# A change to a kernel

A Trainium2 kernel in raw Bass. Each change is traced through the code before it is run; then its result is given, and at the end why.

## The inputs

From the reference program:

~~~python
kernel_name = 'mk_xattn_seq_d2_seqx_r2_f9e0b3'
~~~

The reference program's inputs, by name, type and shape:

~~~text
x: float32 [64, 256, 512]
ctx_512: float32 [64, 256, 256]
L0_xattn_Wq: float32 [512, 512]
L0_xattn_bq: float32 [512]
L0_xattn_Wk: float32 [256, 512]
L0_xattn_bk: float32 [512]
L0_xattn_Wv: float32 [256, 512]
L0_xattn_bv: float32 [512]
L0_xattn_Wo: float32 [512, 512]
L0_xattn_bo: float32 [512]
L1_xattn_Wq: float32 [512, 512]
L1_xattn_bq: float32 [512]
L1_xattn_Wk: float32 [256, 512]
L1_xattn_bk: float32 [512]
L1_xattn_Wv: float32 [256, 512]
L1_xattn_bv: float32 [512]
L1_xattn_gamma: float32 [512]
L1_xattn_beta: float32 [512]
~~~

## The kernel

This version passes the check below. Parts that the changes do not touch are left out, as marked.

~~~python
import concourse.bass as bass
from concourse import mybir
from contextlib import ExitStack
P = 128
NSEQ, S, D, L = 64, 256, 512, 256
H = 512
PAIRS = NSEQ // 2
DT, LT, HT, ST = D // P, L // P, H // P, S // P
# ... lines 9 to 17 stand in the diff
SC_FRONT = ["S0a", "S0b"]
class Ring:
    def __init__(self, front, body):
        self.front, self.body = front, body
        self.last = [n for n in body if n not in front or n in ("G2", "G3")]
# ... lines 23 to 26 left out
    def number(self, name, i, last=False):
        if i is None:
            return self.index(name, i, last)
        return i * len(self.body) + (len(self.front) + self.index(name, i, last))
    def bank(self, name, i, last=False):
        return self.index(name, i, last) % 2
TP, PJ, SC, OT = (Ring(TP_FRONT, TP_BODY), Ring(PJ_FRONT, PJ_BODY), Ring(SC_FRONT, SC_BODY),
                  Ring([], OT_BODY))
def build(nc, x, ctxt, Wq0, bq0, Wk0, Wv0, bv0, Wo0, bo0, Wq1, Wk1, bk1, Wv1, bv1, gamma, beta, out):
# ... lines 36 to 38 left out
    c_v = ctxt.rearrange("(n s) (p q) d -> n p s (q d)", s=2, q=ST)
    o_v = out.rearrange("(n s) (p q) d -> n p s (q d)", s=2, q=ST)
    with ExitStack() as stack:
        def sb(name, shape, dt=f32):
            return stack.enter_context(nc.sbuf_tensor(name, shape, dt))
        def split(name, shape):
            return [sb(name + "_hi", shape, f32r), sb(name + "_lo", shape, f32r)]
        def sem(name):
            return stack.enter_context(nc.semaphore(name))
        ident = sb("ident", [P, P])
        A0 = split("A0", [P, DT, L])
# ... lines 50 to 57 stand in the diff
        bv1_b = sb("bv1_b", [P, D])
        gamma_b = sb("gamma_b", [P, D])
        beta_b = sb("beta_b", [P, D])
        bcol = sb("bcol", [P, 3, HT])
        half = sb("half", [P, 2 * ST])
        X = sb("X", [P, 2 * ST, D])
        R = [sb(f"R{n}", [P, 2 * ST, D]) for n in range(2)]
        Y = sb("Y", [P, 2 * ST, D])
        C = sb("C", [P, 2 * ST, L])
# ... lines 67 to 71 left out
        E0 = sb("E0", [P, 2 * ST, S])
        PT = split("PT", [P, 2, ST, S])
        PcT = split("PcT", [P, 2, LT, S])
        yT = split("yT", [P, 2, DT, S])
# ... lines 76 to 85 stand in the diff
        ve, rstd, nmu, nmr = (sb(n, [P, 4]) for n in ("ve", "rstd", "nmu", "nmr"))
        bank = [stack.enter_context(nc.psum_tensor(f"bank{n}", [P, 512], f32)) for n in range(8)]
        tp_bank, pj_bank, sc_bank, ot_bank = bank[0:2], bank[2:4], bank[4:6], bank[6:8]
        w_in = [sem(f"w_in{n}") for n in range(7)]
        b_in = sem("b_in")
        const_set = sem("const_set")
        su_full = sem("su_full")
        su_act, su_dve = sem("su_act"), sem("su_dve")
        x_in, c_in, y_out = sem("x_in"), sem("c_in"), sem("y_out")
        tp_full, tp_hi, tp_free = sem("tp_full"), sem("tp_hi"), sem("tp_free")
        pj_full, pj_hi, pj_free = sem("pj_full"), sem("pj_hi"), sem("pj_free")
        sc_full, sc_free = sem("sc_full"), sem("sc_free")
        ot_full, ot_free = sem("ot_full"), sem("ot_free")
        neg_max = sem("neg_max")
        rz1_set = sem("rz1_set")
# ... lines 101 to 108 stand in the diff
        Y_mul = sem("Y_mul")
# ... lines 110 to 122 stand in the diff
        block = stack.enter_context(nc.Block())
        def fp(ap):
            return ap.bitcast(f32)
        @block.sync
        def _(sp):
            def rows(a):
                return a.rearrange("(t p) n -> p t n", p=P)
            sp.dma_start(WqN, rows(Wq0)).then_inc(w_in[0], 16)
# ... lines 131 to 142 stand in the diff
                first = isinstance(n, int) and n == 1
                sp.wait_ge(tp_full, TP.number("cT1", None if first else n - 2) + 1)
                sp.wait_ge(Cs_set, n)
                sp.dma_start(C[:, :, :].rearrange("p (s q) l -> p s (q l)", s=2), c_v[n]).then_inc(c_in, 16)
                sp.wait_ge(R_set, n)
                sp.dma_start(X[:, :, :].rearrange("p (s q) d -> p s (q d)", s=2), x_v[n]).then_inc(x_in, 16)
            def store(i):
# ... lines 150 to 167 stand in the diff
                for n, s in enumerate(src):
                    last = nc.tensor.transpose(dst[:, n * P:(n + 1) * P], s, ident[:, :])
                return last
            pe.wait_ge(const_set, 2)
            pe.wait_ge(w_in[0], 16)
            for h in range(HT):
                transposes(bank[h], [WqN[:, d, h::HT] for d in range(DT)]).then_inc(su_full, 1)
            pe.wait_ge(w_in[1], 16)
            for h in range(0, HT, 2):
                transposes(bank[4 + h // 2], [WkN[:, l, k::HT] for k in (h, h + 1)
                                              for l in range(LT)]).then_inc(su_full, 1)
            pe.wait_ge(w_in[2], 16)
            for h in range(0, HT, 2):
                transposes(bank[6 + h // 2], [WvN[:, l, k::HT] for k in (h, h + 1)
                                              for l in range(LT)]).then_inc(su_full, 1)
            pe.wait_ge(su_act, 4)
            pe.wait_ge(su_dve, 3)
# ... lines 185 to 191 left out
            pe.wait_ge(b_in, 7 * 16)
# ... lines 193 to 208 left out
            pe.wait_ge(su_dve, 10)
            pe.wait_ge(w_in[4], 16)
            for h in range(HT):
                transposes(bank[h], [WqN[:, d, h::HT] for d in range(DT)]).then_inc(su_full, 1)
            pe.wait_ge(w_in[5], 16)
            for h in range(0, HT, 2):
                transposes(bank[4 + h // 2], [WkN[:, l, k::HT] for k in (h, h + 1)
                                              for l in range(LT)]).then_inc(su_full, 1)
            pe.wait_ge(su_act, 11)
            pe.wait_ge(su_dve, 12)
# ... lines 219 to 221 left out
                                            start=(h == 0), stop=(h == HT - 1))
            last.then_inc(su_full, 1)
            for d in range(DT):
                for h in range(HT):
# ... lines 226 to 232 stand in the diff
                    pe.wait_ge(free, k - 1)
            def tp(name, i, last, src):
                take(TP, name, i, last, tp_free)
                transposes(tp_bank[TP.bank(name, i, last)], src).then_inc(tp_full, 1)
            def tp_ready(name, i, last):
                pe.wait_ge(tp_free, TP.number(name, i, last) + 1)
            def pj_ready(name, i, last):
                pe.wait_ge(pj_free, PJ.number(name, i, last) + 1)
            def cT_(l, i):
                tp(f"cT{l}", i, False, [C[:, r, l * P:(l + 1) * P] for r in range(4)])
            def xT_(d, i):
                tp(f"xT{d}", i, False, [X[:, r, d * P:(d + 1) * P] for r in range(4)])
            def u_(l, i):
                take(PJ, f"u{l}", i, False, pj_free)
                product(pj_bank[PJ.bank(f"u{l}", i)][:, :], lambda a, t: A0[a][:, t, l * P:(l + 1) * P],
                        lambda b, t: xT[b][:, t, :], DT).then_inc(pj_full, 1)
            def G_(d, i, last):
                take(PJ, f"G{d}", i, last, pj_free)
                product(pj_bank[PJ.bank(f"G{d}", i, last)][:, :],
                        lambda a, t: A1T[a][:, t, d * P:(d + 1) * P],
                        lambda b, t: cT[b][:, t, :], LT).then_inc(pj_full, 1)
# ... lines 254 to 269 left out
            def Pc_(s, i, last, par):
                name = "P" + "ab"[s]
                tp_ready("PT" + "ab"[s], i, last)
                if s == 0:
                    pe.wait_ge(Cs_set, i + 1)
                take(PJ, name, i, last, pj_free)
                for l in range(LT):
                    done = product(pj_bank[PJ.bank(name, i, last)][:, l * S:(l + 1) * S],
                                   lambda a, t: Cs[par][a][:, 2 * s + t, l * P:(l + 1) * P],
                                   lambda b, t: PT[b][:, s, t, :], ST)
                done.then_inc(pj_full, 1)
            def out_(r, i, last):
                s, q = divmod(r, ST)
                if q == 0:
                    pj_ready("P" + "ab"[s], i, last)
                take(OT, f"out{r}", i, last, ot_free)
                product(ot_bank[OT.bank(f"out{r}", i)][:, :], lambda a, t: PcT[a][:, s, t, q * P:(q + 1) * P],
                        lambda b, t: Bv[b][:, t, :], LT).then_inc(ot_full, 1)
            def yT_(s, n, i, last):
                pe.wait_ge(ot_free, OT.number(f"out{2 * s + 1}", i, last) + 1)
                tp(f"yT{'ab'[s]}{n}", i, last, [R_(i, last)[:, 2 * s + q, d * P:(d + 1) * P]
                                                for d in (2 * n, 2 * n + 1) for q in range(ST)])
            def S1_(s, i, last):
# ... lines 293 to 297 left out
                for m in range(ST):
                    c = s * S + m * P
                    done = product(sc_bank[SC.bank(name, i, last)][:, m * S:(m + 1) * S],
                                   lambda a, t: G[a][:, t, c:c + P],
                                   lambda b, t: yT[b][:, s, t, :], DT)
                done.then_inc(sc_full, 1)
            def wc_(s, i, last, par):
                name = "w" + "ab"[s]
                pe.wait_ge(w_lo, 2 * i + (s + 1))
                take(PJ, name, i, last, pj_free)
                for l in range(LT):
                    done = product(pj_bank[PJ.bank(name, i, last)][:, l * S:(l + 1) * S],
                                   lambda a, t: Cs[par][a][:, 2 * s + t, l * P:(l + 1) * P],
                                   lambda b, t: w[b][:, s, t, :], ST)
# ... lines 312 to 332 stand in the diff
            pe.wait_ge(c_in, 16)
            cT_(0, None)
            cT_(1, None)
# ... lines 336 to 346 left out
            def body(i, par, last):
                R_now[0] = R[par]
                PT_(0, i, last)
# ... lines 350 to 398 stand in the diff
            body(1, 1, False)
            with pe.Fori(1, PAIRS // 2 - 1) as j:
                body(2 * j, 0, False)
                body(2 * j + 1, 1, False)
# ... lines 403 to 405 left out
        def _(act):
            def copy(dst, src, **kw):
                return nc.scalar.activation(dst, src, ACT.Copy, **kw)
            for n, v in enumerate((bq0, bv0, bk1)):
                act.dma_start(bcol[:, n, :], v.rearrange("(p t) -> p t", p=P)).then_inc(b_in, 16)
            for dst, v in ((c1_b, bo0), (bv1_b, bv1), (gamma_b, gamma), (beta_b, beta)):
                act.dma_start(dst[:, :], v.rearrange("(a n) -> a n", a=1).to_broadcast([P, D])
                              ).then_inc(b_in, 16)
            for h in range(HT):
                act.wait_ge(su_full, h + 1)
                copy(WqT[:, h, :], bank[h][:, :]).then_inc(su_act, 1)
            act.wait_ge(su_full, 10)
            for n in range(2):
                copy(A0[0][:, 2 * n:2 * n + 2, :], bank[n][:, :].rearrange("p (a b) -> p a b", a=2),
                     scale=SCALE).then_inc(su_act, 1)
            act.wait_ge(su_full, 12)
            copy(Bv[0][:, 0, :], bank[4][:, :])
            copy(Bv[0][:, 1, :], bank[5][:, :]).then_inc(su_act, 1)
            for h in range(HT):
                act.wait_ge(su_full, 14 + h)
                copy(WqT[:, h, :], bank[h][:, :]).then_inc(su_act, 1)
            act.wait_ge(w_in[6], 16)
            copy(V1[0][:, :, :], WvN).then_inc(su_act, 1)
# ... lines 429 to 438 stand in the diff
                src = pj_bank[PJ.bank(name, i, last)][:, :]
                if bias is None:
# ... lines 441 to 450 stand in the diff
                                                sc_bank[SC.bank(name, i, last)][:, q * S:(q + 1) * S],
                                                ACT.Exp, bias=nmax[:, r:r + 1], accum_out=Z[:, r:r + 1])
                done.then_inc(sc_free, 1)
            def w_(s, i):
                act.wait_ge(rz1_set, 2 * i + (s + 1))
                for m in range(ST):
                    r = 2 * s + m
# ... lines 458 to 473 stand in the diff
                    if not (isinstance(i, int) and i == 0):
                        act.wait_ge(y_out, 16 * i)
                nc.scalar.activation(Y[:, r, :], R[par][:, r, :], ACT.Identity, bias=nmr[:, r:r + 1],
                                     scale=rstd[:, r:r + 1]).then_inc(Y_set, 1)
            def context(i, par):
                act.wait_ge(c_in, 16 * i + 16)
                if not (isinstance(i, int) and i < 2):
                    act.wait_ge(pj_full, PJ.number("wb", i - 2) + 1)
                copy(Cs[par][0][:, :, :], C[:, :, :]).then_inc(Cs_hi, 1)
            def cT_(l, i):
                tp(f"cT{l}", i, False, cT[0][:, l, :])
            def xT_(d, i):
                tp(f"xT{d}", i, False, xT[0][:, d, :])
            def u_(l, i):
                pj(f"u{l}", i, False, uT[0][:, l, :], c0[:, l:l + 1])
            def G_(d, i, last):
# ... lines 490 to 497 stand in the diff
                xT_(d, None)
            u_(0, None)
# ... lines 500 to 549 stand in the diff
                body(2 * j, 0, False)
                body(2 * j + 1, 1, False)
            body(PAIRS - 2, 0, False)
            body(PAIRS - 1, 1, True)
            for r in range(4):
                normalise(r, PAIRS - 1, 1)
        @block.vector
        def _(dve):
# ... lines 558 to 563 stand in the diff
                nc.vector.tensor_copy(WkT[:, h:h + 2, :], bank[4 + h // 2][:, :].rearrange(
# ... lines 565 to 571 stand in the diff
                dve.wait_ge(su_full, 7 + h // 2)
                nc.vector.tensor_copy(WvT[:, h:h + 2, :], bank[6 + h // 2][:, :].rearrange(
                    "p (a b) -> p a b", a=2)).then_inc(su_dve, 1)
            for n in range(2):
                dve.wait_ge(su_act, 5 + n)
                nc.vector.scalar_tensor_tensor(
                    A0[1][:, 2 * n:2 * n + 2, :].rearrange("p a b -> p (a b)"), bank[n][:, :], SCALE,
                    fp(A0[0][:, 2 * n:2 * n + 2, :].rearrange("p a b -> p (a b)")),
                    ALU.mult, ALU.subtract).then_inc(su_dve, 1)
            dve.wait_ge(su_full, 11)
            nc.vector.tensor_scalar(c0[:, :], bank[2][:, 0:LT], SCALE, None, ALU.mult).then_inc(su_dve, 1)
            dve.wait_ge(su_act, 7)
            minus(Bv[1][:, 0, :], bank[4][:, :], Bv[0][:, 0, :])
            minus(Bv[1][:, 1, :], bank[5][:, :], Bv[0][:, 1, :]).then_inc(su_dve, 1)
            dve.wait_ge(su_full, 13)
            nc.vector.tensor_tensor(c1_b[:, :], bank[3][:, :], c1_b[:, :], ALU.add).then_inc(su_dve, 1)
            for h in range(0, HT, 2):
                dve.wait_ge(su_full, 18 + h // 2)
                nc.vector.tensor_copy(WkT[:, h:h + 2, :], bank[4 + h // 2][:, :].rearrange(
                    "p (a b) -> p a b", a=2)).then_inc(su_dve, 1)
            dve.wait_ge(su_act, 12)
            minus(V1[1][:, :, :], WvN, V1[0][:, :, :]).then_inc(su_dve, 1)
            for l in range(LT):
                dve.wait_ge(su_act, 13 + l)
                nc.vector.scalar_tensor_tensor(A1T[1][:, l, :], bank[6 + l][:, :], SCALE,
                                               fp(A1T[0][:, l, :]), ALU.mult, ALU.subtract
# ... lines 598 to 605 stand in the diff
            def pj(name, i, last, dst, hi, bias=None):
                dve.wait_ge(pj_hi, PJ.number(name, i, last) + 1)
                src = pj_bank[PJ.bank(name, i, last)][:, :]
                if bias is None:
                    minus(dst, src, hi).then_inc(pj_free, 1)
                else:
                    nc.vector.scalar_tensor_tensor(dst, src, bias, fp(hi), ALU.add, ALU.subtract
                                                   ).then_inc(pj_free, 1)
            def maxima(layer, s, i, last):
                name = f"S{layer}" + "ab"[s]
                dve.wait_ge(sc_full, SC.number(name, i, last) + 1)
                nmax = nmax0 if layer == 0 else nmax1
                nc.vector.tensor_reduce(nmax[:, 2 * s:2 * s + 2],
                                        sc_bank[SC.bank(name, i, last)][:, :].rearrange("p (a b) -> p a b", a=ST),
                                        AX.X, ALU.max, negate=True).then_inc(neg_max, 1)
            def cT_(l, i):
                tp(f"cT{l}", i, False, cT[1][:, l, :], cT[0][:, l, :])
            def xT_(d, i):
                tp(f"xT{d}", i, False, xT[1][:, d, :], xT[0][:, d, :])
            def u_(l, i):
                pj(f"u{l}", i, False, uT[1][:, l, :], uT[0][:, l, :], c0[:, l:l + 1])
            def G_(d, i, last):
# ... lines 628 to 633 stand in the diff
            def x1(r, i, last, par):
# ... lines 635 to 643 stand in the diff
                                               ).then_inc(ot_free, 1)
            def w_inv(s, i, last):
                dve.wait_ge(sc_free, SC.number("S1" + "ab"[s], i, last) + 1)
                nc.vector.reciprocal(rz1[:, 2 * s:2 * s + 2], Z1[:, 2 * s:2 * s + 2]).then_inc(rz1_set, 1)
            def w_(s, i):
                dve.wait_ge(w_hi, 2 * i + (s + 1))
                for m in range(ST):
                    r = 2 * s + m
                    done = nc.vector.scalar_tensor_tensor(w[1][:, s, m, :], E1[:, r, :], rz1[:, r:r + 1],
                                                          fp(w[0][:, s, m, :]), ALU.mult, ALU.subtract)
# ... lines 654 to 674 stand in the diff
                nc.vector.tensor_scalar(nmu[:, :], msum[:, :, 0], -0.5, None, ALU.mult).then_inc(mv_set, 1)
            for l in range(LT):
                cT_(l, None)
            for d in range(DT):
                xT_(d, None)
            u_(0, None)
            u_(1, None)
            G_(0, None, False)
# ... lines 683 to 736 stand in the diff
            pool.wait_ge(const_set, 1)
            nc.gpsimd.affine_select(out=ident[:, :], in_=ident[:, :], compare_op=ALU.not_equal, fill=1.0,
                                    base=0, pattern=[[-1, P]], channel_multiplier=1).then_inc(const_set, 1)
            def context(i, par):
                pool.wait_ge(Cs_hi, i + 1)
                nc.gpsimd.tensor_tensor(Cs[par][1][:, :, :], C[:, :, :], fp(Cs[par][0][:, :, :]),
                                        ALU.subtract).then_inc(Cs_set, 1)
            def residual(i, par, first=False):
                pool.wait_ge(tp_full, TP.number("xT3", None if first else i - 1) + 1)
                if not (isinstance(i, int) and i < 2):
                    pool.wait_ge(Y_set, 4 * i - 4)
# ... lines 748 to 758 stand in the diff
                pool.wait_ge(norm_step, i + 1)
                nc.gpsimd.tensor_tensor(nmr[:, :], nmu[:, :], rstd[:, :], ALU.mult).then_inc(norm_set, 1)
            def finish(i):
                for r in range(5):
                    if r < 4:
                        pool.wait_ge(Y_set, 4 * i + (r + 1))
                        nc.gpsimd.tensor_tensor(Y[:, r, :], Y[:, r, :], gamma_b[:, :], ALU.mult
                                                ).then_inc(Y_mul, 1)
                    if r > 0:
                        pool.wait_ge(Y_mul, 4 * i + r)
                        done = nc.gpsimd.tensor_tensor(Y[:, r - 1, :], Y[:, r - 1, :], beta_b[:, :], ALU.add)
                done.then_inc(Y_done, 1)
            def body(i, par, first=False):
# ... lines 772 to 782 stand in the diff
            with pool.Fori(1, PAIRS // 2 - 1) as j:
# ... lines 784 to 794 stand in the diff
def kernel(**inputs):
    import numpy as _np
    import concourse.bacc as _bacc
# ... lines 798 to 809 left out
~~~

## The check

Each version is built for the chip and then run in the instruction-level simulator with its race detector on. The run must end, and the outputs must be finite and agree with the reference within bounds. A version can fail by a data race, a semaphore race, a deadlock, NaN or inf, wrong values, a read of memory that it has not written, or a refusal by the build. The simulator fills memory that was never written with NaN and refuses most reads of bytes that still belong to an earlier tile.

## Change 1, to the kernel above

~~~diff
--- before.py
+++ after.py
@@ -9,9 +9,10 @@
 W = 2 * S
 SCALE = float(H) ** -0.5
 EPS = 1e-6
-TP_BODY = ["PTa", "PTb", "cT0", "cT1", "xT0", "xT1", "xT2", "xT3", "yTa0", "yTa1", "yTb0", "yTb1"]
+TP_BODY = ["PTa", "PTb", "cT0", "cT1", "xT0", "xT1", "xT2", "xT3", "yTa0", "yTa1", "yTb0", "yTb1",
+           "sa", "sb"]
 PJ_BODY = ["G2", "G3", "Pa", "Pb", "u0", "u1", "wa", "G0", "wb", "G1"]
-SC_BODY = ["S1a", "S1b", "S0a", "S0b", "sa", "sb"]
+SC_BODY = ["S1a", "S0a", "S1b", "S0b"]
 OT_BODY = ["out0", "out1", "out2", "out3", "pred0", "pred1", "pred2", "pred3"]
 TP_FRONT = ["cT0", "cT1", "xT0", "xT1", "xT2", "xT3"]
 PJ_FRONT = ["u0", "u1", "G0", "G1"]
@@ -50,8 +51,10 @@
         Bv = split("Bv", [P, LT, D])
         A1T = split("A1T", [P, LT, D])
         V1 = split("V1", [P, LT, D])
-        ones = sb("ones", [P, 2], f32r)
+        pick = sb("pick", [P, P], f32r)
+        pick_f = sb("pick_f", [P, P])
         ones_f = sb("ones_f", [P, P])
+        bvK = sb("bvK", [P, D], f32r)
         c0 = sb("c0", [P, LT])
         g1 = sb("g1", [P, DT])
         c1_b = sb("c1_b", [P, D])
@@ -76,10 +79,9 @@
         E1 = sb("E1", [P, 2 * ST, S])
         w = split("w", [P, 2, ST, S])
         wcT = split("wcT", [P, 2, LT, S])
-        sbv = sb("sbv", [P, 2, D])
+        srow = sb("srow", [P, 2, S], f32r)
         nmax0, Z0, rz0 = sb("nmax0", [P, 4]), sb("Z0", [P, 4]), sb("rz0", [P, 4])
         nmax1, Z1, rz1 = sb("nmax1", [P, 4]), sb("Z1", [P, 4]), sb("rz1", [P, 4])
-        s_sb = sb("s_sb", [P, 4])
         stats = sb("stats", [P, 4, 6])
         msum = sb("msum", [P, 4, 2])
         mdif, msq, vin = (sb(n, [P, 4]) for n in ("mdif", "msq", "vin"))
@@ -101,8 +103,6 @@
         w_hi, w_lo = sem("w_hi"), sem("w_lo")
         Cs_set = sem("Cs_set")
         R_set = sem("R_set")
-        sbv_set = sem("sbv_set")
-        R_sbv = sem("R_sbv")
         mv_set = sem("mv_set")
         norm_set = sem("norm_set")
         Y_set = sem("Y_set")
@@ -110,13 +110,14 @@
         Y_done = sem("Y_done")
         Cs_hi = sem("Cs_hi")
         norm_step = sem("norm_step")
-        dve_step = sem("dve_step")
+        rz0_set = sem("rz0_set")
+        ln_step = sem("ln_step")
         XS = X[:, :, :].rearrange("p a b -> p (a b)")
         WqN = R[0][:, :, :]
         WqT = R[1][:, :, :]
         WkN = E0[:, :, :].rearrange("p a b -> p (a b)").rearrange("p (t n) -> p t n", t=LT)
         WkT = E1[:, :, :]
-        WvN = sbv[:, :, :]
+        WvN = C[:, :, :].rearrange("p a b -> p (a b)").rearrange("p (t n) -> p t n", t=LT)
         WvT = XS[:, 0:HT * L].rearrange("p (t n) -> p t n", t=HT)
         WoN = Y[:, :, :]
         bvw = XS[:, HT * L:HT * L + HT * P].rearrange("p (t n) -> p t n", t=HT)
@@ -131,12 +132,13 @@
             sp.dma_start(WkN, rows(Wk0)).then_inc(w_in[1], 16)
             sp.dma_start(WvN, rows(Wv0)).then_inc(w_in[2], 16)
             sp.dma_start(WoN, Wo0.rearrange("(p t) n -> p t n", p=P)).then_inc(w_in[3], 16)
-            sp.dma_start(C[:, :, :].rearrange("p (s q) l -> p s (q l)", s=2), c_v[0]).then_inc(c_in, 16)
             sp.wait_ge(su_full, 6)
             sp.dma_start(WqN, rows(Wq1)).then_inc(w_in[4], 16)
             sp.dma_start(WkN, rows(Wk1)).then_inc(w_in[5], 16)
             sp.wait_ge(su_full, 8)
             sp.dma_start(WvN, rows(Wv1)).then_inc(w_in[6], 16)
+            sp.wait_ge(su_dve, 13)
+            sp.dma_start(C[:, :, :].rearrange("p (s q) l -> p s (q l)", s=2), c_v[0]).then_inc(c_in, 16)
             sp.wait_ge(su_full, 13)
             sp.dma_start(X[:, :, :].rearrange("p (s q) d -> p s (q d)", s=2), x_v[0]).then_inc(x_in, 16)
             def load(n):
@@ -150,18 +152,19 @@
                 sp.wait_ge(Y_done, i + 1)
                 sp.dma_start(o_v[i], Y[:, :, :].rearrange("p (s q) d -> p s (q d)", s=2)).then_inc(y_out, 16)
             load(1)
-            with sp.Fori(2, PAIRS) as n:
+            load(2)
+            with sp.Fori(3, PAIRS) as n:
                 load(n)
-                store(n - 2)
-            store(PAIRS - 2)
-            store(PAIRS - 1)
+                store(n - 3)
+            for n in range(PAIRS - 3, PAIRS):
+                store(n)
             sp.wait_ge(y_out, 16 * PAIRS)
         @block.tensor
         def _(pe):
-            def product(dst, stat, mov, k):
+            def product(dst, stat, mov, k, first=True):
                 for t in range(k):
                     for n, (a, b) in enumerate(((0, 0), (0, 1), (1, 0))):
-                        last = nc.tensor.matmul(dst, stat(a, t), mov(b, t), start=(t == 0 and n == 0),
+                        last = nc.tensor.matmul(dst, stat(a, t), mov(b, t), start=(first and t == 0 and n == 0),
                                                 stop=(t == k - 1 and n == 2))
                 return last
             def transposes(dst, src):
@@ -226,7 +229,7 @@
                     last = nc.tensor.matmul(bank[5][:, d:d + 1], WqT[:, h, d * P:(d + 1) * P],
                                             bcol[:, 2, h:h + 1], start=(h == 0), stop=(h == HT - 1))
             last.then_inc(su_full, 1)
-            pe.wait_ge(su_dve, 16)
+            pe.wait_ge(su_dve, 17)
             def take(ring, name, i, last, free):
                 k = ring.number(name, i, last)
                 if not (isinstance(k, int) and k < 2):
@@ -312,21 +315,23 @@
                 done.then_inc(pj_full, 1)
             def s_(s, i, last):
                 name = "s" + "ab"[s]
-                take(SC, name, i, last, sc_free)
-                for q in range(ST):
-                    for t in range(ST):
-                        for a in range(2):
-                            done = nc.tensor.matmul(sc_bank[SC.bank(name, i, last)][:, 2 * q:2 * q + 2],
-                                                    w[a][:, s, t, q * P:(q + 1) * P], ones[:, :],
-                                                    start=(t == 0 and a == 0), stop=(t == ST - 1 and a == 1))
-                done.then_inc(sc_full, 1)
+                take(TP, name, i, last, tp_free)
+                dst = tp_bank[TP.bank(name, i, last)][:, 0:S]
+                for t in range(ST):
+                    for b in range(2):
+                        done = nc.tensor.matmul(dst, pick[:, :], w[b][:, s, t, :], start=(t == 0 and b == 0),
+                                                stop=(t == ST - 1 and b == 1))
+                done.then_inc(tp_full, 1)
             def pred_(r, i, last):
                 s, q = divmod(r, ST)
                 if q == 0:
                     pj_ready("w" + "ab"[s], i, last)
+                    tp_ready("s" + "ab"[s], i, last)
                 take(OT, f"pred{r}", i, last, ot_free)
-                product(ot_bank[OT.bank(f"pred{r}", i)][:, :], lambda a, t: wcT[a][:, s, t, q * P:(q + 1) * P],
-                        lambda b, t: V1[b][:, t, :], LT).then_inc(ot_full, 1)
+                dst = ot_bank[OT.bank(f"pred{r}", i)][:, :]
+                nc.tensor.matmul(dst, srow[:, s, q * P:(q + 1) * P], bvK[:, :], start=True, stop=False)
+                product(dst, lambda a, t: wcT[a][:, s, t, q * P:(q + 1) * P],
+                        lambda b, t: V1[b][:, t, :], LT, first=False).then_inc(ot_full, 1)
             R_now = [None]
             def R_(i, last):
                 return R_now[0]
@@ -350,49 +355,42 @@
                 G_(2, i, last)
                 PT_(1, i, last)
                 G_(3, i, last)
-                Pc_(0, i, last, par)
                 if not last:
                     pe.wait_ge(c_in, 16 * i + 32)
                     cT_(0, i)
+                Pc_(0, i, last, par)
+                if not last:
+                    cT_(1, i)
                 Pc_(1, i, last, par)
                 if not last:
-                    cT_(1, i)
-                out_(0, i, last)
-                if not last:
                     pe.wait_ge(x_in, 16 * i + 32)
-                    xT_(0, i)
-                out_(1, i, last)
-                if not last:
-                    xT_(1, i)
-                out_(2, i, last)
-                if not last:
-                    xT_(2, i)
-                out_(3, i, last)
-                if not last:
-                    xT_(3, i)
+                for r in range(4):
+                    if not last:
+                        xT_(r, i)
+                    out_(r, i, last)
                 yT_(0, 0, i, last)
                 if not last:
                     tp_ready("xT3", i, last)
                     u_(0, i)
                 yT_(0, 1, i, last)
+                if not last:
+                    u_(1, i)
                 yT_(1, 0, i, last)
-                if not last:
-                    u_(1, i)
+                S1_(0, i, last)
                 yT_(1, 1, i, last)
-                S1_(0, i, last)
-                S1_(1, i, last)
                 if not last:
                     pj_ready("u1", i, last)
                     S0_(0, i)
+                S1_(1, i, last)
+                wc_(0, i, last, par)
+                if not last:
                     S0_(1, i)
-                wc_(0, i, last, par)
-                if not last:
                     G_(0, i, last)
                 s_(0, i, last)
                 wc_(1, i, last, par)
+                s_(1, i, last)
                 if not last:
                     G_(1, i, last)
-                s_(1, i, last)
                 for r in range(4):
                     pred_(r, i, last)
             body(0, 0, False)
@@ -429,10 +427,10 @@
             act.wait_ge(su_full, 20)
             for l in range(LT):
                 copy(A1T[0][:, l, :], bank[6 + l][:, :], scale=SCALE).then_inc(su_act, 1)
-            def tp(name, i, last, dst):
+            def tp(name, i, last, dst, cols=slice(0, 512)):
                 k = TP.number(name, i, last)
                 act.wait_ge(tp_full, k + 1)
-                copy(dst, tp_bank[TP.bank(name, i, last)][:, :]).then_inc(tp_hi, 1)
+                copy(dst, tp_bank[TP.bank(name, i, last)][:, cols]).then_inc(tp_hi, 1)
             def pj(name, i, last, dst, bias=None):
                 k = PJ.number(name, i, last)
                 act.wait_ge(pj_full, k + 1)
@@ -441,10 +439,10 @@
                     copy(dst, src).then_inc(pj_hi, 1)
                 else:
                     nc.scalar.activation(dst, src, ACT.Identity, bias=bias).then_inc(pj_hi, 1)
-            def exps(layer, s, i, last, count):
+            def exps(layer, s, i, last):
                 name = f"S{layer}" + "ab"[s]
                 E, Z, nmax = (E0, Z0, nmax0) if layer == 0 else (E1, Z1, nmax1)
-                act.wait_ge(neg_max, count)
+                act.wait_ge(neg_max, SC.number(name, i, last) + 1)
                 for q in range(ST):
                     r = 2 * s + q
                     done = nc.scalar.activation(E[:, r, :],
@@ -458,16 +456,7 @@
                     done = copy(w[0][:, s, m, :], E1[:, r, :], scale=rz1[:, r:r + 1])
                 done.then_inc(w_hi, 1)
             def s_(s, i, last):
-                name = "s" + "ab"[s]
-                act.wait_ge(sc_full, SC.number(name, i, last) + 1)
-                copy(s_sb[:, 2 * s:2 * s + 2], sc_bank[SC.bank(name, i, last)][:, 0:2 * ST:2]
-                     ).then_inc(sc_free, 1)
-                act.wait_ge(sc_free, SC.number(name, i, last) + 1)
-                for q in range(ST):
-                    r = 2 * s + q
-                    if not (isinstance(i, int) and i == 0 and r < 2):
-                        act.wait_ge(R_sbv, 4 * i + (r - 1))
-                    copy(sbv[:, q, :], bv1_b[:, :], scale=s_sb[:, r:r + 1]).then_inc(sbv_set, 1)
+                tp("s" + "ab"[s], i, last, srow[:, s, :], slice(0, S))
             def normalise(r, i, par):
                 if r == 0:
                     act.wait_ge(norm_set, i + 1)
@@ -490,8 +479,15 @@
                 pj(f"G{d}", i, last, G[0][:, d, :], g1[:, d:d + 1])
             def flat(t, s):
                 return t[:, s, :, :].rearrange("p a b -> p (a b)")
+            def yT_(s, n, i, last):
+                tp(f"yT{'ab'[s]}{n}", i, last, yT[0][:, s, 2 * n:2 * n + 2, :].rearrange("p a b -> p (a b)"))
+            act.wait_ge(b_in, 7 * 16)
+            for r in (0, 32):
+                copy(bvK[r:r + 1, :], bv1_b[r:r + 1, :])
+            copy(w[0][64:65, :, :, :].rearrange("p a b c -> p (a b c)")[:, 0:D], bv1_b[64:65, :]
+                 ).then_inc(su_act, 1)
             context(0, 0)
-            act.wait_ge(su_dve, 16)
+            act.wait_ge(su_dve, 17)
             for l in range(LT):
                 cT_(l, None)
             for d in range(DT):
@@ -500,50 +496,52 @@
             u_(1, None)
             G_(0, None, False)
             G_(1, None, False)
-            exps(0, 0, None, False, 1)
-            exps(0, 1, None, False, 2)
+            exps(0, 0, None, False)
+            exps(0, 1, None, False)
             def body(i, par, last, first=False):
-                nm = 4 * i + 2
                 tp("PTa", i, last, flat(PT[0], 0))
                 G_(2, i, last)
                 tp("PTb", i, last, flat(PT[0], 1))
-                if not last:
+                G_(3, i, last)
+                if not last:
+                    cT_(0, i)
+                pj("Pa", i, last, flat(PcT[0], 0))
+                if not last:
+                    cT_(1, i)
                     context(i + 1, 1 - par)
-                G_(3, i, last)
-                pj("Pa", i, last, flat(PcT[0], 0))
-                if not last:
-                    cT_(0, i)
                 pj("Pb", i, last, flat(PcT[0], 1))
                 if not last:
-                    cT_(1, i)
-                for r in range(4):
-                    if not last:
-                        xT_(r, i)
-                    if not first:
-                        normalise(r, i - 1, 1 - par)
-                tp("yTa0", i, last, yT[0][:, 0, 0:2, :].rearrange("p a b -> p (a b)"))
+                    for d in range(DT):
+                        xT_(d, i)
+                yT_(0, 0, i, last)
                 if not last:
                     u_(0, i)
-                tp("yTa1", i, last, yT[0][:, 0, 2:4, :].rearrange("p a b -> p (a b)"))
-                tp("yTb0", i, last, yT[0][:, 1, 0:2, :].rearrange("p a b -> p (a b)"))
+                yT_(0, 1, i, last)
+                if not first:
+                    normalise(0, i - 1, 1 - par)
+                    normalise(1, i - 1, 1 - par)
                 if not last:
                     u_(1, i)
-                tp("yTb1", i, last, yT[0][:, 1, 2:4, :].rearrange("p a b -> p (a b)"))
-                exps(1, 0, i, last, nm + 1)
+                yT_(1, 0, i, last)
+                if not first:
+                    normalise(2, i - 1, 1 - par)
+                    normalise(3, i - 1, 1 - par)
+                yT_(1, 1, i, last)
+                exps(1, 0, i, last)
                 w_(0, i)
-                exps(1, 1, i, last, nm + 2)
+                if not last:
+                    exps(0, 0, i, last)
+                exps(1, 1, i, last)
                 w_(1, i)
-                if not last:
-                    exps(0, 0, i, last, nm + 3)
                 pj("wa", i, last, flat(wcT[0], 0))
                 if not last:
-                    exps(0, 1, i, last, nm + 4)
+                    exps(0, 1, i, last)
                     G_(0, i, last)
                 s_(0, i, last)
                 pj("wb", i, last, flat(wcT[0], 1))
+                s_(1, i, last)
                 if not last:
                     G_(1, i, last)
-                s_(1, i, last)
             body(0, 0, False, True)
             body(1, 1, False)
             with act.Fori(1, PAIRS // 2 - 1) as j:
@@ -558,6 +556,8 @@
             def minus(dst, src, hi):
                 return nc.vector.tensor_tensor(dst, src, fp(hi), ALU.subtract)
             nc.vector.memset(half[:, :], -0.5)
+            nc.vector.memset(pick_f[:, :], 0.0)
+            nc.vector.memset(fp(bvK[:, :]), 0.0)
             nc.vector.memset(ones_f[:, :], 1.0).then_inc(su_dve, 1)
             for h in range(0, HT, 2):
                 dve.wait_ge(su_full, 5 + h // 2)
@@ -565,7 +565,9 @@
                     "p (a b) -> p a b", a=2)).then_inc(su_dve, 1)
             dve.wait_ge(b_in, 7 * 16)
             dve.wait_ge(su_dve, 1)
-            nc.vector.tensor_copy(ones[:, :], ones_f[:, 0:2])
+            nc.vector.tensor_copy(pick[:, :], pick_f[:, :])
+            for c in (0, 32, 64):
+                nc.vector.tensor_copy(pick[:, c:c + 1], ones_f[:, 0:1])
             for h in range(HT):
                 nc.vector.tensor_scalar(bvw[:, h, :], ones_f[:, :], bcol[:, 1, h:h + 1], None, ALU.mult)
             for h in range(0, HT, 2):
@@ -598,8 +600,11 @@
                                                ).then_inc(su_dve, 1)
             dve.wait_ge(su_full, 21)
             nc.vector.tensor_scalar(g1[:, :], bank[5][:, 0:DT], SCALE, None, ALU.mult).then_inc(su_dve, 1)
-            dve.wait_ge(su_dve, 16)
-            steps = [0]
+            dve.wait_ge(su_act, 15)
+            nc.vector.tensor_tensor(bvK[64:65, :], bv1_b[64:65, :],
+                                    fp(w[0][64:65, :, :, :].rearrange("p a b c -> p (a b c)")[:, 0:D]),
+                                    ALU.subtract).then_inc(su_dve, 1)
+            dve.wait_ge(su_dve, 17)
             def tp(name, i, last, dst, hi):
                 dve.wait_ge(tp_hi, TP.number(name, i, last) + 1)
                 minus(dst, tp_bank[TP.bank(name, i, last)][:, :], hi).then_inc(tp_free, 1)
@@ -628,6 +633,11 @@
                 pj(f"G{d}", i, last, G[1][:, d, :], G[0][:, d, :], g1[:, d:d + 1])
             def flat(t, s):
                 return t[:, s, :, :].rearrange("p a b -> p (a b)")
+            def s_(s, i, last):
+                name = "s" + "ab"[s]
+                dve.wait_ge(tp_hi, TP.number(name, i, last) + 1)
+                minus(srow[32:33, s, :], tp_bank[TP.bank(name, i, last)][32:33, 0:S], srow[32:33, s, :]
+                      ).then_inc(tp_free, 1)
             def yT_(s, n, i, last):
                 tp(f"yT{'ab'[s]}{n}", i, last, *[yT[a][:, s, 2 * n:2 * n + 2, :].rearrange(
                     "p a b -> p (a b)") for a in (1, 0)])
@@ -635,9 +645,9 @@
                 if r == 0:
                     sums = SC.number("S0b", None) if isinstance(i, int) and i == 0 else SC.number("S0b", i - 1)
                     dve.wait_ge(sc_free, sums + 1)
-                    nc.vector.reciprocal(rz0[:, :], Z0[:, :]).then_inc(dve_step, 1)
+                    nc.vector.reciprocal(rz0[:, :], Z0[:, :]).then_inc(rz0_set, 1)
                     dve.wait_ge(R_set, i + 1)
-                    dve.wait_ge(dve_step, 7 * i + 1)
+                    dve.wait_ge(rz0_set, i + 1)
                 dve.wait_ge(ot_full, OT.number(f"out{r}", i, last) + 1)
                 nc.vector.scalar_tensor_tensor(R[par][:, r, :], ot_bank[OT.bank(f"out{r}", i)][:, :],
                                                rz0[:, r:r + 1], R[par][:, r, :], ALU.mult, ALU.add
@@ -654,21 +664,22 @@
                 done.then_inc(w_lo, 1)
             def x2(r, i, last, par):
                 dve.wait_ge(ot_full, OT.number(f"pred{r}", i, last) + 1)
-                dve.wait_ge(R_sbv, 4 * i + (r + 1))
                 nc.vector.tensor_tensor(R[par][:, r, :], ot_bank[OT.bank(f"pred{r}", i)][:, :],
                                         R[par][:, r, :], ALU.add).then_inc(ot_free, 1)
-                dve.wait_ge(ot_free, OT.number(f"pred{r}", i, last) + 1)
-                nc.vector.bn_stats(stats[:, r, :], R[par][:, r, :]).then_inc(dve_step, 1)
+            def statistics(r, i, par):
+                if r == 0:
+                    dve.wait_ge(ot_free, 8 * i + 8)
+                nc.vector.bn_stats(stats[:, r, :], R[par][:, r, :]).then_inc(ln_step, 1)
             def variances(i):
-                dve.wait_ge(dve_step, 7 * i + 5)
+                dve.wait_ge(ln_step, 6 * i + 4)
                 nc.vector.tensor_tensor(msum[:, :, :], stats[:, :, 1:3], stats[:, :, 4:6], ALU.add)
                 nc.vector.tensor_tensor(mdif[:, :], stats[:, :, 1], stats[:, :, 4], ALU.subtract
-                                        ).then_inc(dve_step, 1)
-                dve.wait_ge(dve_step, 7 * i + 6)
+                                        ).then_inc(ln_step, 1)
+                dve.wait_ge(ln_step, 6 * i + 5)
                 nc.vector.scalar_tensor_tensor(msq[:, :], mdif[:, :], 0.25, mdif[:, :], ALU.mult, ALU.mult)
                 nc.vector.tensor_scalar(vin[:, :], msum[:, :, 1], 1.0 / D, EPS, ALU.mult, ALU.add
-                                        ).then_inc(dve_step, 1)
-                dve.wait_ge(dve_step, 7 * i + 7)
+                                        ).then_inc(ln_step, 1)
+                dve.wait_ge(ln_step, 6 * i + 6)
                 if not (isinstance(i, int) and i == 0):
                     dve.wait_ge(norm_set, i)
                 nc.vector.tensor_tensor(ve[:, :], vin[:, :], msq[:, :], ALU.add)
@@ -683,54 +694,62 @@
             G_(1, None, False)
             maxima(0, 0, None, False)
             maxima(0, 1, None, False)
-            def body(i, par, last):
+            def body(i, par, last, first=False):
                 tp("PTa", i, last, flat(PT[1], 0), flat(PT[0], 0))
                 G_(2, i, last)
                 tp("PTb", i, last, flat(PT[1], 1), flat(PT[0], 1))
                 G_(3, i, last)
+                if not last:
+                    cT_(0, i)
                 pj("Pa", i, last, flat(PcT[1], 0), flat(PcT[0], 0))
                 if not last:
-                    cT_(0, i)
+                    cT_(1, i)
                 pj("Pb", i, last, flat(PcT[1], 1), flat(PcT[0], 1))
-                if not last:
-                    cT_(1, i)
                 for r in range(4):
-                    x1(r, i, last, par)
+                    if not first:
+                        statistics(r, i - 1, 1 - par)
                     if not last:
                         xT_(r, i)
+                    x1(r, i, last, par)
                 yT_(0, 0, i, last)
+                if not first:
+                    variances(i - 1)
                 if not last:
                     u_(0, i)
                 yT_(0, 1, i, last)
+                if not last:
+                    u_(1, i)
                 yT_(1, 0, i, last)
-                if not last:
-                    u_(1, i)
+                maxima(1, 0, i, last)
                 yT_(1, 1, i, last)
-                maxima(1, 0, i, last)
+                if not last:
+                    maxima(0, 0, i, last)
                 w_inv(0, i, last)
                 w_(0, i)
                 maxima(1, 1, i, last)
                 w_inv(1, i, last)
                 w_(1, i)
-                if not last:
-                    maxima(0, 0, i, last)
+                pj("wa", i, last, flat(wcT[1], 0), flat(wcT[0], 0))
+                if not last:
                     maxima(0, 1, i, last)
-                pj("wa", i, last, flat(wcT[1], 0), flat(wcT[0], 0))
-                if not last:
                     G_(0, i, last)
+                s_(0, i, last)
                 pj("wb", i, last, flat(wcT[1], 1), flat(wcT[0], 1))
+                s_(1, i, last)
                 if not last:
                     G_(1, i, last)
                 for r in range(4):
                     x2(r, i, last, par)
-                variances(i)
-            body(0, 0, False)
+            body(0, 0, False, True)
             body(1, 1, False)
             with dve.Fori(1, PAIRS // 2 - 1) as j:
                 body(2 * j, 0, False)
                 body(2 * j + 1, 1, False)
             body(PAIRS - 2, 0, False)
             body(PAIRS - 1, 1, True)
+            for r in range(4):
+                statistics(r, PAIRS - 1, 1)
+            variances(PAIRS - 1)
         @block.gpsimd
         def _(pool):
             nc.gpsimd.memset(ident[:, :], 0.0).then_inc(const_set, 1)
@@ -748,11 +767,6 @@
                 for r in range(4):
                     done = nc.gpsimd.tensor_tensor(R[par][:, r, :], X[:, r, :], c1_b[:, :], ALU.add)
                 done.then_inc(R_set, 1)
-            def add_sbv(i, par):
-                for r in range(4):
-                    pool.wait_ge(sbv_set, 4 * i + (r + 1))
-                    nc.gpsimd.tensor_tensor(R[par][:, r, :], R[par][:, r, :], sbv[:, r % 2, :], ALU.add
-                                            ).then_inc(R_sbv, 1)
             def scales(i):
                 pool.wait_ge(mv_set, i + 1)
                 nc.gpsimd.tensor_tensor(rstd[:, :], ve[:, :], half[:, :], ALU.pow).then_inc(norm_step, 1)
@@ -772,11 +786,11 @@
                 context(i + 1, 1 - par)
                 if not first:
                     scales(i - 1)
+                residual(i + 1, 1 - par)
+                if not first:
                     finish(i - 1)
-                residual(i + 1, 1 - par)
-                add_sbv(i, par)
             context(0, 0)
-            pool.wait_ge(su_dve, 16)
+            pool.wait_ge(su_dve, 10)
             residual(0, 0, True)
             body(0, 0, True)
             body(1, 1)
@@ -784,11 +798,9 @@
                 body(2 * j, 0)
                 body(2 * j + 1, 1)
             body(PAIRS - 2, 0)
-            scales(PAIRS - 2)
-            finish(PAIRS - 2)
-            add_sbv(PAIRS - 1, 1)
-            scales(PAIRS - 1)
-            finish(PAIRS - 1)
+            for i in (PAIRS - 2, PAIRS - 1):
+                scales(i)
+                finish(i)
 _INS = ["x", "ctx_512", "L0_xattn_Wq", "L0_xattn_bq", "L0_xattn_Wk", "L0_xattn_Wv", "L0_xattn_bv",
         "L0_xattn_Wo", "L0_xattn_bo", "L1_xattn_Wq", "L1_xattn_Wk", "L1_xattn_bk", "L1_xattn_Wv",
         "L1_xattn_bv", "L1_xattn_gamma", "L1_xattn_beta"]
~~~

### Trace

1. Hunks in diff order.
- Lists: `TP_BODY` gains sa, sb (14 names). `SC_BODY` becomes S1a, S0a, S1b, S0b (4 names).
- Buffers: `pick`, `pick_f`, `bvK`, `srow` enter. `ones`, `sbv`, `s_sb` leave.
- Semaphores: `rz0_set`, `ln_step` replace `dve_step`. `sbv_set`, `R_sbv` go.
- `WvN` moves onto C. The first C load moves behind `su_dve` 13, and stores lag three loads.
- PE: `product` gets `first`, the setup wait becomes 17, `s_` writes a TP bank, `pred_` adds a bias matmul, and the body is reordered.
- ACT: `exps` takes its count from the ring, `s_` is a `tp` copy, bvK rows are set, and `normalise` moves.
- DVE: pick/bvK setup, a new `s_`, and `statistics` and `variances` delayed by one pair.
- Pool: `add_sbv` goes, `residual` precedes `finish`, and the wait becomes 10.

2. Setup counts. su_dve: ones 1, WkT 2-3, WvT 4-5, A0 lo 6-7, c0 8, Bv 9, c1_b 10, WkT 11-12, V1 13, A1T 14-15, g1 16, bvK row 64 gives 17. su_act: 4, 6, 7, 11, 12, 14, then 15 for the w scratch. All waits on 17, 15, 13 and 10 match. Pool needs `c1_b`, complete at 10; writing R[0] over WqN is held by `tp_full` for the front xT3, which PE issues after its setup reads.

3. `WvN` on C is 4*256 = 1024 floats, viewed as 2 by 512. Wv1 lands after su_full 8, when the Wv0 transposes are done. C(0) is loaded after su_dve 13, the last WvN reader; ACT's V1 copy is before it through `dve.wait_ge(su_act, 12)`. Does ACT stop in `context(0, 0)` before giving DVE its 15? No: the su_act increment is issued before `context`. That circle is open.

4. bvK. DVE zeroes it before the su_dve 1 increment. ACT writes rows 0 and 32 after su_full 20, which follows PE waits on su_dve. Row 64 is bv minus the rounded bv in w[0], both inputs starting at partition 64, one quadrant. ACT overwrites w[0] only after its own wait for 17. Written bytes cover the whole tensor. The memset goes through an f32 view into an f32r matmul operand; the Trainium skill does not say whether a build check refuses that, so some risk stays.

5. `pick` is copied whole from zero, then columns 0, 32 and 64 are overwritten with no wait between two DVE writes. The skill's Vector engine page says the next op does not start until the pipe empties, yet warns only of stale same-engine reads. Here nothing is read from pick in between: sources are `pick_f` and `ones_f`, both complete at su_dve 1. The values would end as ones. Whether the detector objects to this write pair is the remaining doubt.

6. Arithmetic of the bias. `pick.T @ w` over t and both halves gives the column sum on rows 0, 32, 64 and zero elsewhere. ACT stores it rounded in all rows of srow; DVE turns row 32 into bank minus rounded value. With bvK rows hi, hi, lo, the matmul gives hi*hi + lo*hi + hi*lo, the same three-term scheme as `product`. Stationary is [128,128], moving [128,512], one bank. It has `start=True`; `product(..., first=False)` has no start and adds. Right.

7. TP ring: number is 14i+6+index and bank is index mod 2; 14 and 6 are even, so bank parity equals number parity. PE issue order: PTa, PTb, cT0, cT1, xT0-3, yTa0, yTa1, yTb0, yTb1, sa, sb. ACT and DVE use the same order. For i=0, sa is 18 and sb 19; PTa of i=1 is 20. In the last pair 8 names remain, even positions unchanged. Does srow get overwritten early? ACT waits tp_full of the next sa, which PE issues after the old preds.

8. SC ring: front 0, 1; pair i has S1a 4i+2, S0a 4i+3, S1b 4i+4, S0b 4i+5. PE, DVE maxima and ACT exps follow that order. neg_max takes one increment per item, so `SC.number + 1` is exact. Last pair: S1a 126, S1b 127, banks 0 and 1, following S0b 125 on bank 1. Sound.

9. Circle in the middle? PE S1b needs S1a freed: ACT exps(1,0) needs only DVE maxima(1,0). DVE then waits for S0a, which PE issues before S1b and which needs u1 and the old S0b. ACT w_(0) needs w_inv(0), reached after maxima(0,0). wa needs w_lo, given before maxima(1,1). S0b needs exps(0,0), which follows w_(0) on ACT. No cycle. G0 rewrites G after S1b in PE order. The cT buffer is rewritten after G3, its last reader.

10. PJ order on all three engines: G2, G3, Pa, Pb, u0, u1, wa, G0, wb, G1. It matches the list. ACT's `context(i+1)` ahead of Pb needs c_in 16i+32, held by Cs_set i+1 from the previous pool body, so it arrives.

11. Delayed norm. ln_step has 4+1+1 = 6 per pair; waits 6i+4, +5, +6 are exact. `statistics(0, i-1)` waits ot_free 8(i-1)+8, every pred of that pair. R[1-par] is rewritten by residual(i+1) only at Y_set 4i, after normalise(i-1). With `R_sbv` gone, does x2 read R after x1 is complete? x1's ot_free feeds PE yT, then tp_hi, on which DVE waits. Covered, and PE's yT reads with it.

12. Stores. normalise(0,1) needs y_out 16 from store(0), which follows load(3): that needs cT1 of pair 1, Cs_set 3 and R_set 3. Pool body(1) sets both, with residual(2) needing Y_set 4 from normalise(.,0), itself after scales(0). For pair i, store(i-2) comes after load(i+1), needing R_set i+1 from pool body i-1. Tail: loads end at 31, stores 29, 30, 31 follow. ACT's final normalise waits norm_set 32, from scales(31) after finish(30). No hang.

13. Space: added 512+512+2048+2048 = 5120 bytes, removed 4096+8+16. Growth is about 1 KiB; the full total rests partly on lines left out.

14. Left out: the bodies of `PT_`, `S0_` and the start of `S1_`. Their waits by name follow the rings; nothing printed contradicts them.

15. Weighing: counts, banks, liveness and arithmetic close. The riskiest new access is srow as a matmul operand, closed by `tp_ready("s" + "ab"[s], i, last)`. Leftover doubts are the pick write pair and the f32 memset of bvK. The forecast is a pass.

Verdict before the run: it passes the check (chance of passing: 77 in 100).

### Result

The version failed with a data race.

~~~text
RaceCondition: Single-core race (core 0)
WRITE(pick) without proper synchronization with prior op WRITE(pick) which is DVE instruction #7, but this WRITE is only synchronized with DVE instructions through #4.
Prior Instruction I-3135 : DVE TensorCopy wait:S[su_dve]>=1 out=[dt.float32r@pick_set:[[128, 128], [1, 128]]] in=[dt.float32@pick_f_set:[[128, 128], [1, 128]]] 
Current Instruction I-3136 : DVE TensorCopy out=[dt.float32r@pick_set:[[128, 128], [1, 1]]] in=[dt.float32@ones_f_set:[[128, 128], [1, 1]]] 
~~~

## Trying a fix

Step 5 left this pair in doubt: I-3135 writes all of `pick`, I-3136 rewrites column 0, and the one wait, `su_dve` at 1, covers only DVE instructions through #4, not #7. Columns 32 and 64 repeat it. Disjoint writes remove the overlap without another count.

~~~diff
--- before.py
+++ after.py
@@ -566,7 +566,7 @@
             dve.wait_ge(b_in, 7 * 16)
             dve.wait_ge(su_dve, 1)
-            nc.vector.tensor_copy(pick[:, :], pick_f[:, :])
-            for c in (0, 32, 64):
+            for c, e in ((0, 32), (32, 64), (64, P)):
                 nc.vector.tensor_copy(pick[:, c:c + 1], ones_f[:, 0:1])
+                nc.vector.tensor_copy(pick[:, c + 1:e], pick_f[:, c + 1:e])
             for h in range(HT):
                 nc.vector.tensor_scalar(bvw[:, h, :], ones_f[:, :], bcol[:, 1, h:h + 1], None, ALU.mult)
~~~

The six copies write columns 0, 1 to 31, 32, 33 to 63, 64 and 65 to 127, so each column is written once and none stays unwritten. Their sources are complete at `su_dve` 1, and PE still waits for 17. No count or space changes. The remaining risk is a later fault that this early stop hid, in `srow`, the bias matmul or the delayed statistics; the printed order supports a pass. Chance of passing: 80 in 100.

The patched version passed the check.

The run confirms that the six disjoint copies pass with every wait and count unchanged; the patched version was not run on a chip. The patch cures the overlap, since no column of `pick` is written twice in setup. It adds no ordering and keeps the whole change, at the price of two more DVE copies than the failing version. The remaining hunks passed only together.

## Why change 1 failed

The deciding rule comes from the race message: program order on DVE does not order two overlapping writes. Before the change the tile in this place had one writer, `nc.vector.tensor_copy(ones[:, :], ones_f[:, 0:2])`, so no second write needed ordering.

The simulator run does not show whether a chip would end with wrong values in `pick`. The Trainium skill's VectorE page reports stale same-engine reads after writes, while this pair is one write over another.

The trace in hindsight. Step 5 reached the exact pair and then let it go. It leaned on the VectorE page's statement that the next op waits for the pipe to empty, and on the fact that nothing reads `pick` in between.

The same section calls that gap no data-visibility fence, and the page adds that an op not held can start earlier. Both copies start in the same quadrant in input and output, so under the page's model the second is not held. The absence of a reader says nothing about write after write.

The printed code showed the gap: neither copy carries `then_inc`, and no wait stands between them. Elsewhere a dependent DVE step has a semaphore, as with `dve.wait_ge(rz0_set, i + 1)` after the reciprocal.

Step 15 listed the write pair as a leftover doubt, yet the forecast was a pass. The other doubt, the f32 memset of `bvK`, stands unchanged in the patched version and was accepted. The setup counts of step 2, the ring numbers of steps 7 and 8 and the space growth of step 13, about 1 KiB, hold.

To carry over. When raw Bass code writes a tile on DVE and then rewrites part of it on DVE, look for a semaphore wait that covers the first write or an explicit drain between the two, or make the two writes disjoint. The race detector does not take program order as that ordering, even if nothing reads the tile in between.
